# A change to a kernel

A Trainium2 kernel in Tile for eight cores. Each change is traced through the code before it is run; then its result is given, and at the end why.

## The inputs

From the reference program:

~~~python
kernel_name = 'mk_conv_seq_d1_conv_nchw256_3f3193'
~~~

The reference program's inputs, by name, type and shape, before any split over the cores:

~~~text
x: bfloat16 [32, 256, 28, 28]
L0_conv_w_conv1: bfloat16 [256, 256, 4, 3]
L0_conv_w_center: bfloat16 [256, 256, 1, 1]
L0_conv_b_center: bfloat16 [256]
L0_conv_gamma: bfloat16 [256]
L0_conv_beta: bfloat16 [256]
~~~

## The kernel

This version passes the check below.

~~~python
import ml_dtypes
import numpy as np
from concourse import mybir, bass
from concourse.libnrt import PhysicalAddress
from concourse.replica_groups import get_dma_mask_from_physical, logical_to_physical_core_id
BF = mybir.dt.bfloat16
F32 = mybir.dt.float32
ALU = mybir.AluOpType
ACTF = mybir.ActivationFunctionType
ENG = mybir.EngineType
AXX = mybir.AxisListType.X
EPS = 1e-5
NI = 4
HW = 784
def input_shard_spec():
    return {"x": (("core_a", "core_b", "hbm"), None, None, None)}
TAPS = [(-1, 1.0), (1, 1.0), (2, 1.0), (4, 1.0), (5, 1.0), (0, 1 / 2), (3, 1 / 2),
        (7, 1 / 11), (10, 1 / 11), (8, 1 / 11), (11, 1 / 11), (6, 1 / 14), (9, 1 / 14)]
VALID = [(0, 28, 0, 28), (0, 27, 0, 28), (0, 27, 1, 28), (1, 28, 0, 28), (1, 28, 0, 27),
         (0, 28, 0, 27), (0, 28, 1, 28),
         (0, 26, 0, 28), (2, 28, 0, 28), (0, 27, 2, 28), (1, 28, 0, 26), (0, 28, 0, 26), (0, 28, 2, 28)]
SHIFT = [(0, 0), (1, 0), (1, -1), (-1, 0), (-1, 1)]
WBATCH = [(0, 1), (1, 5), (5, 7), (7, 11), (11, 13)]
L0A, L0B, L1A, L1B = [0, 1, 2, 3, 4], [5, 6], [7, 9, 11], [8, 10, 12]
ORDER = L0A + L0B + L1A + L1B
GROUPS = [(0, 64, 2), (64, 64, 2), (128, 64, 2), (192, 32, 4), (224, 32, 4)]
NEAR, FAR = ((1, 1), (4, 2)), ((2, 2), (6, 2))
def kernel(tc, ins, outs):
    nc = tc.nc
    x = ins["x"].rearrange("i c h w -> c i (h w)")
    xi = ins["x"].rearrange("i c h w -> i c (h w)")
    w1 = ins["L0_conv_w_conv1"].rearrange("o c h w -> o c (h w)")
    wc = ins["L0_conv_w_center"]
    out = outs[0].rearrange("i c h w -> i c (h w)")
    sel_np = np.zeros((128, 2, 128), np.float32)
    p = np.arange(128)
    for k, (m, wgt) in enumerate([(64, 1 / 16), (32, 1 / 32)]):
        sel_np[:, k, :] = ((p[:, None] % m) == (p[None, :] % m)) * wgt
    ident_d = nc.inline_tensor(np.eye(128, dtype=np.float32).astype(ml_dtypes.bfloat16))
    sel_d = nc.inline_tensor(sel_np.reshape(128, 256))
    with (
        tc.sbuf_pool(name="sb", bufs=1) as pool,
        tc.psum_pool(name="ps", bufs=1) as pp,
        tc.tile_pool(name="dr", bufs=1, space=bass.MemoryType.DRAM) as dpool,
    ):
        xc = [pool.tile([128, 2, HW], BF, name=f"xc{i}") for i in range(NI)]
        v2 = [pool.tile([128, 2, 29, 28], BF, name=f"v2_{i}") for i in range(NI)]
        S = [[pool.tile([128, 2, VALID[t][1] - VALID[t][0], VALID[t][3] - VALID[t][2]], BF, name=f"s{t}_{i}")
              for i in range(NI)] for t in L1A]
        b32 = [pool.tile([128, 2, 33, 30], BF, name=f"b32_{i}") for i in range(NI)]
        b33 = [pool.tile([128, 2, 30, 30], BF, name=f"b33_{i}") for i in range(NI)]
        b34 = [pool.tile([128, 2, 31, 30], BF, name=f"b34_{i}") for i in range(NI)]
        RX, RXD = 7 * 2 * HW, 8 * HW
        arena = pool.tile([128, RX + RXD + 2], BF, name="arena")
        used = [0]
        def carve(*shape):
            n = int(np.prod(shape))
            v = arena[:, used[0]:used[0] + n]
            used[0] += n
            assert used[0] <= RX + RXD
            if len(shape) == 3:
                v = v.rearrange("p (a b c) -> p a b c", a=shape[0], b=shape[1])
            elif len(shape) == 2:
                v = v.rearrange("p (a b) -> p a b", a=shape[0])
            return v
        h2s = [carve(2, 37, 30) for k in range(2)]
        h5s = [carve(2, 32, 30) for k in range(2)]
        h3 = carve(2, 32, 30)
        wraw = [carve(256, 12) for o in range(2)]
        wcr = carve(2, 256)
        warm = carve(384)
        rx = arena[:, 0:RX].rearrange("p (s q f) -> p s q f", s=7, q=2)
        rxD = arena[:, RX:RX + RXD].rearrange("p (s f) -> p s f", s=8)
        wt = [[pool.tile([128, 2 * (b - a), 128], BF, name=f"wt{o}_{a}") for (a, b) in WBATCH] for o in range(2)]
        ident = pool.tile([128, 128], BF, name="ident")
        sel = pool.tile([128, 2, 128], F32, name="sel")
        ones8 = pool.tile([8, 1], F32, name="ones8")
        zero_t = pool.tile([1, 1], F32, name="zero_t")
        prm = pool.tile([3, 256], BF, name="prm")
        prmx = pool.tile([3, 5, 128], BF, name="prmx")
        par = pool.tile([128, 5, 3], F32, name="par")
        held = [pool.tile([128, 392], F32, name=f"held{k}") for k in range(2)]
        res = [pool.tile([128, 2, HW], BF, name=f"res{g}") for g in range(3)] + [pool.tile([128, 1, HW], BF, name="res3")]
        resD = pool.tile([128, 8, HW], BF, name="resD")
        mvD = pool.tile([128, 8, 2], F32, name="mvD")
        ys = [pool.tile([128, 2, HW], BF, name=f"y{g}") for g in range(2)]
        ys += [ys[0], pool.tile([128, 1, HW], BF, name="y3")]
        rs = [pool.tile([8, 256], F32, name=f"rs{g}") for g in range(4)]
        recv1 = dpool.tile([8, 2, 128, HW], BF, name="recv1")
        recv3 = dpool.tile([8, 128, HW], BF, name="recv3")
        def load_x(i):
            nc.sync.dma_start(out=xc[i][:], in_=x[:, i, :].rearrange("(k p) f -> p k f", p=128))
        def load_w(a, n):
            nc.sync.dma_start(out=wraw[a // 128][a % 128:a % 128 + n], in_=w1[a:a + n])
        nc.sync.dma_start(out=ident[:], in_=ident_d[:, :])
        nc.scalar.dma_start(out=wcr, in_=wc.rearrange("(o p) c h w -> p o (c h w)", p=128))
        load_x(0)
        load_w(0, 64)
        load_x(1)
        load_w(64, 64)
        load_x(2)
        load_x(3)
        for i in (2, 3):
            nc.sync.dma_start(out=v2[i][:, :, 0:28, :].rearrange("p k r c -> p k (r c)"),
                              in_=x[:, i, :].rearrange("(k p) f -> p k f", p=128))
        load_w(128, 128)
        def late_loads():
            for k, nm in enumerate(("gamma", "beta", "b_center")):
                nc.sync.dma_start(out=prm[k:k + 1, :], in_=ins["L0_conv_" + nm].rearrange("(a c) -> a c", a=1))
            nc.sync.dma_start(out=sel[:].rearrange("p a b -> p (a b)"), in_=sel_d[:, :])
            for g, (c0, n, par_imgs) in enumerate(GROUPS):
                for q in range(4 // par_imgs):
                    dst = resD[:, 0, :] if g == 4 else res[g][:, q, :]
                    nc.sync.dma_start(out=dst, in_=xi[par_imgs * q:par_imgs * (q + 1), c0:c0 + n])
        nc.vector.memset(warm, 0.0)
        nc.vector.memset(ones8[:], 1.0)
        nc.vector.memset(zero_t[:], 0.0)
        for k in range(2):
            nc.vector.memset(h2s[k][:, :, 0:4, :], 0.0)
            nc.vector.memset(h2s[k][:, :, 32:37, :], 0.0)
            nc.vector.memset(h2s[k][:, :, 4:32, 0:1], 0.0)
            nc.vector.memset(h5s[k][:, :, 0:2, :], 0.0)
            nc.vector.memset(h5s[k][:, :, 30:32, :], 0.0)
            nc.vector.memset(h5s[k][:, :, 2:30, 28:30], 0.0)
        nc.vector.memset(h3[:, :, 1:2, :], 0.0)
        nc.vector.memset(h3[:, :, 30:32, :], 0.0)
        for i in range(NI):
            nc.vector.memset(b32[i][:, :, 0:2, :], 0.0)
            nc.vector.memset(b32[i][:, :, 31:33, :], 0.0)
        def prep_weights(o, p0, n, batches, tag):
            for bi in batches:
                a, b = WBATCH[bi]
                pt = pp.tile([128, 1024], BF, name="wps", tag=tag, bufs=7 if tag == "conv" else 1)
                k = 0
                for t in range(a, b):
                    for ct in range(2):
                        bn = TAPS[t][0]
                        src = wcr[p0:p0 + n, o, ct * 128:ct * 128 + 128] if bn < 0 else wraw[o][p0:p0 + n, ct * 128:ct * 128 + 128, bn]
                        nc.tensor.transpose(pt[:, k * n:k * n + n], src, ident[p0:p0 + n, p0:p0 + n])
                        k += 1
                nc.scalar.activation(wt[o][bi][:, :, p0:p0 + n], pt[:, 0:k * n].rearrange("p (a b) -> p a b", b=n),
                                     ACTF.Copy, scale=TAPS[a][1])
        def wblk(o, t, ct, c0, n):
            for bi, (a, b) in enumerate(WBATCH):
                if a <= t < b:
                    return wt[o][bi][:, 2 * (t - a) + ct, c0:c0 + n]
        def add(o_, a_, b_):
            nc.vector.tensor_tensor(o_, a_, b_, ALU.add)
        def rows(t):
            return t.rearrange("p k (r c) -> p k r c", c=28)
        def flat(t, a, n):
            return t.rearrange("p k r c -> p k (r c)")[:, :, a:a + n]
        def accumulate(dst, src):
            nc.gpsimd.dma_start(out=dst, in_=src, accum_op=ALU.add)
        def pair_rows(i):
            src = rows(xc[i][:])
            if i < 2:
                nc.gpsimd.tensor_tensor(v2[i][:, :, 1:28, :], src[:, :, 0:27, :], src[:, :, 1:28, :], ALU.add)
                nc.gpsimd.tensor_copy(v2[i][:, :, 0:29:28, :], src[:, :, 0:28:27, :])
            else:
                accumulate(flat(v2[i][:], 28, 756), xc[i][:, :, 0:756])
                nc.gpsimd.tensor_copy(v2[i][:, :, 28, :], src[:, :, 27, :])
        def pool_image(i):
            X = rows(xc[i][:])
            h2, h5 = h2s[i % 2], h5s[i % 2]
            B2, B3, B4 = b32[i], b33[i], b34[i]
            nc.vector.tensor_copy(h2[:, :, 4:32, 1:30:28], X[:, :, :, 0:28:27])
            add(h2[:, :, 4:32, 2:29], X[:, :, :, 0:27], X[:, :, :, 1:28])
            add(h3[:, :, 2:30, 0:28], h2[:, :, 4:32, 0:28], X)
            nc.vector.tensor_copy(h3[:, :, 2:30, 28:30], h2[:, :, 4:32, 28:30])
            add(h5[:, :, 2:30, 0:28], h2[:, :, 4:32, 0:28], h3[:, :, 2:30, 2:30])
            add(B2[:, :, 2:31, :], h3[:, :, 1:30, :], h3[:, :, 2:31, :])
            nc.gpsimd.tensor_tensor(S[0][i][:], B2[:, :, 5:31, 1:29], h5[:, :, 6:32, 0:28], ALU.add)
            add(B3[:], B2[:, :, 1:31, :], h3[:, :, 2:32, :])
            add(B4[:], B2[:, :, 0:31, :], B2[:, :, 2:33, :])
            add(S[1][i][:], B3[:, :, 3:30, 0:26], h2[:, :, 8:35, 0:26])
            late = flat(h2, 8 * 30 + 5, 28 * 30).rearrange("p k (r c) -> p k r c", c=30)[:, :, :, 0:26]
            add(S[2][i][:], B4[:, :, 3:31, 4:30], late)
        def accumulate_maps(i):
            h2, h5 = h2s[i % 2], h5s[i % 2]
            B2, B3, B4 = b32[i], b33[i], b34[i]
            accumulate(flat(B2[:], 2 * 30 + 1, 25 * 30 + 28), flat(h5, 0, 25 * 30 + 28))
            accumulate(flat(B3[:], 4, 26 * 30 + 26), flat(h2, 30 + 5, 26 * 30 + 26))
            accumulate(flat(B4[:], 0, 27 * 30 + 26), flat(h2, 0, 27 * 30 + 26))
        def moving(t, ct, i, r0, r1):
            a, b, c0, c1 = VALID[t]
            if t < 5:
                dy, dx = SHIFT[t]
                return xc[i][:, ct].rearrange("p (r c) -> p r c", c=28)[:, r0 + dy:r1 + dy, c0 + dx:c1 + dx]
            if t == 5:
                return v2[i][:, ct, r0 + 1:r1 + 1, c0 + 1:c1 + 1]
            if t == 6:
                return v2[i][:, ct, r0:r1, c0 - 1:c1 - 1]
            if t == 8:
                return b32[i][:, ct, r0 - a + 2:r1 - a + 2, 1:29]
            if t == 10:
                return b33[i][:, ct, r0 - a:r1 - a, 4:30]
            if t == 12:
                return b34[i][:, ct, r0 - a:r1 - a, 0:26]
            return S[L1A.index(t)][i][:, ct, r0 - a:r1 - a, :]
        def conv_tile():
            return pp.tile([128, 512], F32, name="cps", tag="conv", bufs=7)
        def stat_tile():
            return pp.tile([128, 512], F32, name="sps", tag="stat", bufs=1)
        def conv_taps(ps, g, q, h, taps, js=None):
            c0, n, par_imgs = GROUPS[g]
            for t in taps:
                a, b, x0, x1 = VALID[t]
                r0, r1 = max(a, 14 * h), min(b, 14 * h + 14)
                for ct in range(2):
                    for j in js or range(par_imgs):
                        o_ = ps[j * n:(j + 1) * n, 0:392].rearrange("p (r c) -> p r c", c=28)[:, r0 - 14 * h:r1 - 14 * h, x0:x1]
                        nc.tensor.matmul(o_, lhsT=wblk(c0 // 128, t, ct, c0 % 128, n), rhs=moving(t, ct, q * par_imgs + j, r0, r1),
                                         start=(t == ORDER[0] and ct == 0), stop=(t == ORDER[-1] and ct == 1),
                                         tile_position=(0, j * n))
        with tc.manual_schedule(engines={ENG.PE, ENG.DVE, ENG.Activation, ENG.Pool, ENG.SP}), tc.collective(
                replica_groups=[list(range(8))], sems=15,
                shared_outs=[r[:] for r in rs] + [arena[:, RX + RXD:], resD[:], mvD[:], recv1[:], recv3[:]]) as cc:
            sem_stats = cc.sems[0:4]
            sem_data = [cc.sems[4:6], cc.sems[6:8], cc.sems[8:10], cc.sems[10:12]]
            sem_res, sem_mvD, sem_rawD = cc.sems[12:15]
            def to_rank0(arm, dst, src, sem):
                r = arm.logical % 8
                home = PhysicalAddress.from_phys(logical_to_physical_core_id(arm.logical - r))
                m = get_dma_mask_from_physical(arm.pa.phys, home.phys)
                cc.remote_dma(dst, src, remote_sem=sem, pid=home.pnc, routing_id=home.rid, dma_engine_mask=m)
            def arrivals(arm, sem, runs, times, acquire):
                tot = 0
                for r, n in runs:
                    for k in range(r, r + n):
                        m = get_dma_mask_from_physical(logical_to_physical_core_id(arm.logical + k), arm.pa.phys)
                        tot += bin(m).count("1")
                cc.wait_inc(sem, times * tot, acquire=acquire)
            def moments(mv, st):
                nc.vector.bn_aggr(mv, st[:].rearrange("p a b -> p (a b)"))
                nc.vector.scalar_tensor_tensor(mv[:, 1:2], mv[:, 0:1], mv[:, 0:1], mv[:, 1:2], ALU.mult, ALU.add)
            def send_stats(g):
                mv = pool.tile([128, 2], F32, name=f"mv{g}")
                moments(mv[:], stats[g])
                pr = stat_tile()
                for q in range(2):
                    nc.tensor.matmul(pr[0:1, q * 128:q * 128 + 128], lhsT=mv[:, q:q + 1], rhs=sel[:, g // 3, :], start=True, stop=True)
                row = pool.tile([1, 256], F32, name=f"row{g}")
                nc.scalar.activation(row[:], pr[0:1, 0:256], ACTF.Copy)
                inc = cc.remote_dma_broadcast_einops(rs[g][:], row[:], remote_sem=sem_stats[g], repeat="R p f -> S (R p) f")
                cc.wait_inc(sem_stats[g], inc, acquire=[rs[g][:]])
            def totals(g):
                pt = stat_tile()
                for q in range(2):
                    nc.tensor.matmul(pt[:, q:q + 1], lhsT=rs[g][:, q * 128:q * 128 + 128], rhs=ones8[:], start=True, stop=True)
                return pt
            def coefficients(g, pt):
                tot = pool.tile([128, 8], F32, name=f"tot{g}")
                nc.vector.tensor_copy(tot[:, 0:2], pt[:, 0:2])
                m, e2, var, a, nm, sh = (tot[:, q:q + 1] for q in range(6))
                gamma, beta, bias = (par[:, g, q:q + 1] for q in range(3))
                nc.vector.scalar_tensor_tensor(var, m, m, e2, ALU.mult, ALU.subtract, reverse1=True)
                nc.vector.scalar_tensor_tensor(nm, m, bias, bias, ALU.add, ALU.subtract, reverse1=True)
                nc.vector.tensor_scalar(var, var, 0.0, EPS, ALU.max, ALU.add)
                nc.scalar.activation(var, var, ACTF.Sqrt)
                nc.vector.reciprocal(var, var)
                nc.vector.tensor_tensor(a, var, gamma, ALU.mult)
                nc.vector.scalar_tensor_tensor(sh, nm, a, beta, ALU.mult, ALU.add)
                return a, sh
            def deliver(g):
                c0, n, par_imgs = GROUPS[g]
                nj = 4 // par_imgs
                for arm in tc.SwitchCoreId([ENG.Pool, ENG.SP], n=128):
                    r = arm.logical % 8
                    if r == 0:
                        cc.wait_entry_barrier(synchronizes=[])
                        for i in range(par_imgs):
                            nc.sync.dma_start(out=out[i:4:par_imgs, c0:c0 + n, :].rearrange("q c f -> c q f"),
                                              in_=ys[g][i * n:(i + 1) * n, :, :])
                        for k, runs in enumerate((NEAR, FAR)):
                            if g == 1:
                                acq = [recv1[s:s + m] for s, m in runs]
                            elif g == 3:
                                acq = [recv3[s:s + m] for s, m in runs]
                            else:
                                acq = [rx[:, s - 1:s + m - 1] for s, m in runs]
                            arrivals(arm, sem_data[g][k], runs, 1, acq)
                            for s, m in runs:
                                if g in (1, 3):
                                    src = recv1[s:s + m].rearrange("s q (i c) f -> c (s q i) f", c=n) if g == 1 else \
                                        recv3[s:s + m].rearrange("s (i c) f -> c (s i) f", c=n)
                                    nc.sync.dma_start(out=out[4 * s:4 * (s + m), c0:c0 + n, :].rearrange("m c f -> c m f"), in_=src)
                                else:
                                    for i in range(par_imgs):
                                        nc.sync.dma_start(
                                            out=out[4 * s + i:4 * (s + m):par_imgs, c0:c0 + n, :].rearrange("m c f -> c m f"),
                                            in_=rx[i * n:(i + 1) * n, s - 1:s + m - 1].rearrange("c s q f -> c (s q) f"))
                    else:
                        dst = recv1[r].rearrange("q p f -> p q f") if g == 1 else recv3[r] if g == 3 else rx[:, r - 1]
                        far = any(s <= r < s + m for s, m in FAR)
                        to_rank0(arm, dst, ys[g][:] if nj > 1 else ys[g][:, 0, :], sem_data[g][int(far)])
            def send_to_rank0(*sends):
                for arm in tc.SwitchCoreId([ENG.Pool], n=128):
                    r = arm.logical % 8
                    if r:
                        for dst, src, sem in sends:
                            to_rank0(arm, dst(r), src, sem)
            def close(g):
                a, sh = coefficients(g, totals(g))
                dst = ys[g][:].rearrange("p i f -> p (i f)")
                resid = res[g][:].rearrange("p i f -> p (i f)")
                for k, src in enumerate(srcs[g]):
                    s_ = slice(k * 392, (k + 1) * 392)
                    nc.vector.scalar_tensor_tensor(src, src, a, resid[:, s_], ALU.mult, ALU.add)
                    nc.scalar.activation(dst[:, s_], src, ACTF.Relu, bias=sh)
            def finish_last():
                c0, n, par_imgs = GROUPS[4]
                tot = pool.tile([128, 2], F32, name="totD")
                pt = stat_tile()
                z = [xc[k][:].rearrange("p k f -> p (k f)").bitcast(F32) for k in range(4)]
                everyone = NEAR + FAR
                for arm in tc.SwitchCoreId([ENG.Pool, ENG.SP, ENG.DVE, ENG.Activation, ENG.PE], n=128):
                    if arm.logical % 8:
                        continue
                    cc.wait_entry_barrier(synchronizes=[])
                    arrivals(arm, sem_res, everyone, 1, [resD[:, 1:8, :]])
                    arrivals(arm, sem_mvD, everyone, 1, [mvD[:, 1:8, :]])
                    arrivals(arm, sem_rawD, everyone, 2, [rxD[:, 1:8, :]])
                    nc.vector.tensor_reduce(tot[:], mvD[:].rearrange("p r q -> p q r"), AXX, ALU.add)
                    nc.tensor.matmul(pt[:, 0:2], lhsT=sel[:, 1, :], rhs=tot[:], start=True, stop=True)
                    a, sh = coefficients(4, pt)
                    for s in range(8):
                        nc.vector.scalar_tensor_tensor(z[s % 4], rxD[:, s, :], a, resD[:, s, :], ALU.mult, ALU.add)
                        nc.scalar.activation(rxD[:, s, :], z[s % 4], ACTF.Relu, bias=sh)
                        nc.sync.dma_start(out=out[4 * s:4 * s + 4, c0:c0 + n, :], in_=rxD[:, s, :])
            stats = {g: pool.tile([128, 2 * (4 // GROUPS[g][2]), 6], F32, name=f"st{g}") for g in range(5)}
            srcs = {g: [] for g in range(5)}
            act0 = pool.tile([1, 1], F32, name="act0")
            nc.scalar.activation(act0[:], zero_t[:], ACTF.Sqrt)
            wps = stat_tile()
            for _ in range(9):
                nc.tensor.matmul(wps[:, 0:384], lhsT=warm[:, 0:128], rhs=warm, start=True, stop=True)
            prep_weights(0, 0, 64, [0], "conv")
            pair_rows(0)
            pair_rows(1)
            pool_image(0)
            pair_rows(2)
            pair_rows(3)
            accumulate_maps(0)
            tiles0, tiles1 = [None] * 4, [None] * 4
            QH = [(0, 0), (0, 1), (1, 0), (1, 1)]
            prep_rest = [1, 2, 3, 4]
            prep_weights(0, 0, 64, prep_rest, "conv")
            tiles1[0], tiles1[1] = conv_tile(), conv_tile()
            tiles0 = [conv_tile() for _ in range(4)]
            tiles1[2] = conv_tile()
            for k in (0, 1):
                conv_taps(tiles0[k], 0, *QH[k], L0A)
            for k in (0, 1):
                conv_taps(tiles0[k], 0, *QH[k], L0B)
            prep_weights(0, 64, 64, [0], "stat")
            for k in (2, 3):
                conv_taps(tiles0[k], 0, *QH[k], L0A)
                prep_weights(0, 64, 64, [k - 1], "stat")
            for k in (2, 3):
                conv_taps(tiles0[k], 0, *QH[k], L0B)
                prep_weights(0, 64, 64, [k + 1], "stat")
            late_loads()
            for i in range(1, NI):
                pool_image(i)
                accumulate_maps(i)
            for k in (0, 1, 2):
                conv_taps(tiles1[k], 1, *QH[k], L0A + L0B)
                prep_weights(1, 0, 128, [[0, 2], [1], [3]][k], "stat")
            for g, (c0, n, reps) in enumerate(GROUPS):
                for j in range(reps):
                    nc.scalar.activation(prmx[:, g, j * n:(j + 1) * n], prm[:, c0:c0 + n], ACTF.Copy)
            def finish(g, k, ps):
                nc.vector.bn_stats(stats[g][:, k, :], ps)
                srcs[g].append(ps)
            for k in (0, 1):
                conv_taps(tiles0[k], 0, *QH[k], L1A + L1B)
                finish(0, k, tiles0[k][:, 0:392])
                if k == 0:
                    prep_weights(1, 0, 128, [4], "stat")
                else:
                    ppar = stat_tile()
                    for g in range(5):
                        nc.tensor.matmul(ppar[:, 3 * g:3 * g + 3], lhsT=prmx[:, g, :], rhs=ident[0:3, 0:3], start=True, stop=True)
                    nc.scalar.activation(par[:].rearrange("p a b -> p (a b)"), ppar[:, 0:15], ACTF.Copy)
            send_to_rank0((lambda r: resD[:, r, :], resD[:, 0, :], sem_res))
            for k in (0, 1):
                conv_taps(tiles1[k], 1, *QH[k], L1A + L1B)
                nc.scalar.activation(held[k][:], tiles1[k][:, 0:392], ACTF.Copy)
                if k == 0:
                    for taps in (L1A, L1B):
                        for m in (2, 3):
                            conv_taps(tiles0[m], 0, *QH[m], taps)
                    for m in (2, 3):
                        finish(0, m, tiles0[m][:, 0:392])
            send_stats(0)
            for k in (0, 1):
                finish(1, k, held[k][:])
            conv_taps(tiles1[2], 1, *QH[2], L1A + L1B)
            finish(1, 2, tiles1[2][:, 0:392])
            tiles1[3] = conv_tile()
            conv_taps(tiles1[3], 1, *QH[3], ORDER)
            finish(1, 3, tiles1[3][:, 0:392])
            close(0)
            for g in range(2, 5):
                for k in range(2 * (4 // GROUPS[g][2])):
                    q, h = k // 2, k % 2
                    ps = conv_tile()
                    if k == 0:
                        conv_taps(ps, g, q, h, ORDER[:4])
                        if g == 3:
                            nc.scalar.activation(rx[:, :, 0, 0:1], sel[:, 0, 0:7].unsqueeze(2), ACTF.Copy)
                        send_stats(g - 1)
                        if g != 3:
                            deliver(g - 2)
                        conv_taps(ps, g, q, h, ORDER[4:])
                    elif k == 1:
                        conv_taps(ps, g, q, h, ORDER[:8])
                        close(g - 1)
                        if g == 2:
                            deliver(1)
                        conv_taps(ps, g, q, h, ORDER[8:])
                    else:
                        conv_taps(ps, g, q, h, ORDER)
                    finish(g, k, ps[:, 0:392])
                    if g == 4:
                        if k == 1:
                            moments(mvD[:, 0, :], stats[4])
                            send_to_rank0((lambda r: mvD[:, r, :], mvD[:, 0, :], sem_mvD))
                        piece = slice(392 * k, 392 * k + 392)
                        nc.scalar.activation(rxD[:, 0, piece], ps[:, 0:392], ACTF.Copy)
                        send_to_rank0((lambda r: rxD[:, r, piece], rxD[:, 0, piece], sem_rawD))
            deliver(3)
            finish_last()
~~~

## The check

Each version is built for the chip and then run in the instruction-level simulator with its race detector on. The run must end, and the outputs must be finite and agree with the reference within bounds. A version can fail by a data race, a semaphore race, a deadlock, NaN or inf, wrong values, a read of memory that it has not written, or a refusal by the build. The simulator fills memory that was never written with NaN and refuses most reads of bytes that still belong to an earlier tile. Tile gives a tile its slot at its first write; tiles of one tag take their slots in the order in which the code first writes them, while other ready work may be reordered; a deadlock over slots is found when the kernel is built. The race detector takes semaphore waits and drains, with what follows from them, as order. Queue order serves between TensorE's matmuls and transposes, except in the row-tile case below; on another engine it does not order a compute instruction's write after an earlier compute instruction's read, whatever the distance. It also counts as data races, when nothing orders them, two engines on one PSUM bank and 32-partition quadrant, reads included; two matmuls from different row tiles of one tiling mode into one bank and quadrant; and two Pool instructions in which different Q7 cores both read or both write the same 16 partitions, the cores being counted from each operand's start partition. A wait on an engine's compute instruction covers its earlier compute instructions. Most reads of SBUF or PSUM bytes last written under another tensor's name are refused, padding included.

## Change 1, to the kernel above

~~~diff
--- before.py
+++ after.py
@@ -50,14 +50,14 @@
         b32 = [pool.tile([128, 2, 33, 30], BF, name=f"b32_{i}") for i in range(NI)]
         b33 = [pool.tile([128, 2, 30, 30], BF, name=f"b33_{i}") for i in range(NI)]
         b34 = [pool.tile([128, 2, 31, 30], BF, name=f"b34_{i}") for i in range(NI)]
-        RX, RXD = 7 * 2 * HW, 8 * HW
-        arena = pool.tile([128, RX + RXD + 2], BF, name="arena")
+        RX = 7 * 2 * HW
+        arena = pool.tile([128, 17242], BF, name="arena")
         used = [0]
         def carve(*shape):
             n = int(np.prod(shape))
             v = arena[:, used[0]:used[0] + n]
             used[0] += n
-            assert used[0] <= RX + RXD
+            assert used[0] <= 17240
             if len(shape) == 3:
                 v = v.rearrange("p (a b c) -> p a b c", a=shape[0], b=shape[1])
             elif len(shape) == 2:
@@ -69,8 +69,11 @@
         wraw = [carve(256, 12) for o in range(2)]
         wcr = carve(2, 256)
         warm = carve(384)
-        rx = arena[:, 0:RX].rearrange("p (s q f) -> p s q f", s=7, q=2)
-        rxD = arena[:, RX:RX + RXD].rearrange("p (s f) -> p s f", s=8)
+        last = pool.tile([128, 16, HW], BF, name="last")
+        rx0 = arena[:, 0:RX].rearrange("p (s q f) -> p s q f", s=7, q=2)
+        rx = [rx0, last[:, 1:15, :].rearrange("p (s q) f -> p s q f", q=2), rx0]
+        raw = [last[:, s, :] for s in range(8)]
+        resD = [last[:, 8 + (s - 1) % 8, :] for s in range(8)]
         wt = [[pool.tile([128, 2 * (b - a), 128], BF, name=f"wt{o}_{a}") for (a, b) in WBATCH] for o in range(2)]
         ident = pool.tile([128, 128], BF, name="ident")
         sel = pool.tile([128, 2, 128], F32, name="sel")
@@ -81,12 +84,10 @@
         par = pool.tile([128, 5, 3], F32, name="par")
         held = [pool.tile([128, 392], F32, name=f"held{k}") for k in range(2)]
         res = [pool.tile([128, 2, HW], BF, name=f"res{g}") for g in range(3)] + [pool.tile([128, 1, HW], BF, name="res3")]
-        resD = pool.tile([128, 8, HW], BF, name="resD")
         mvD = pool.tile([128, 8, 2], F32, name="mvD")
         ys = [pool.tile([128, 2, HW], BF, name=f"y{g}") for g in range(2)]
         ys += [ys[0], pool.tile([128, 1, HW], BF, name="y3")]
         rs = [pool.tile([8, 256], F32, name=f"rs{g}") for g in range(4)]
-        recv1 = dpool.tile([8, 2, 128, HW], BF, name="recv1")
         recv3 = dpool.tile([8, 128, HW], BF, name="recv3")
         def load_x(i):
             nc.sync.dma_start(out=xc[i][:], in_=x[:, i, :].rearrange("(k p) f -> p k f", p=128))
@@ -104,13 +105,14 @@
             nc.sync.dma_start(out=v2[i][:, :, 0:28, :].rearrange("p k r c -> p k (r c)"),
                               in_=x[:, i, :].rearrange("(k p) f -> p k f", p=128))
         load_w(128, 128)
+        for k, nm in enumerate(("gamma", "beta", "b_center")):
+            nc.sync.dma_start(out=prm[k:k + 1, :], in_=ins["L0_conv_" + nm].rearrange("(a c) -> a c", a=1))
+        nc.sync.dma_start(out=sel[:].rearrange("p a b -> p (a b)"), in_=sel_d[:, :])
         def late_loads():
-            for k, nm in enumerate(("gamma", "beta", "b_center")):
-                nc.sync.dma_start(out=prm[k:k + 1, :], in_=ins["L0_conv_" + nm].rearrange("(a c) -> a c", a=1))
-            nc.sync.dma_start(out=sel[:].rearrange("p a b -> p (a b)"), in_=sel_d[:, :])
+            nc.vector.memset(res[0][0:1, 0, 0:2], 0.0)
             for g, (c0, n, par_imgs) in enumerate(GROUPS):
                 for q in range(4 // par_imgs):
-                    dst = resD[:, 0, :] if g == 4 else res[g][:, q, :]
+                    dst = resD[0] if g == 4 else res[g][:, q, :]
                     nc.sync.dma_start(out=dst, in_=xi[par_imgs * q:par_imgs * (q + 1), c0:c0 + n])
         nc.vector.memset(warm, 0.0)
         nc.vector.memset(ones8[:], 1.0)
@@ -130,7 +132,7 @@
         def prep_weights(o, p0, n, batches, tag):
             for bi in batches:
                 a, b = WBATCH[bi]
-                pt = pp.tile([128, 1024], BF, name="wps", tag=tag, bufs=7 if tag == "conv" else 1)
+                pt = tag.pop(0) if isinstance(tag, list) else pp.tile([128, 1024], BF, name="wps", tag="stat", bufs=1)
                 k = 0
                 for t in range(a, b):
                     for ct in range(2):
@@ -215,7 +217,7 @@
                                          tile_position=(0, j * n))
         with tc.manual_schedule(engines={ENG.PE, ENG.DVE, ENG.Activation, ENG.Pool, ENG.SP}), tc.collective(
                 replica_groups=[list(range(8))], sems=15,
-                shared_outs=[r[:] for r in rs] + [arena[:, RX + RXD:], resD[:], mvD[:], recv1[:], recv3[:]]) as cc:
+                shared_outs=[r[:] for r in rs] + [arena[:, 17240:], last[:], mvD[:], recv3[:]]) as cc:
             sem_stats = cc.sems[0:4]
             sem_data = [cc.sems[4:6], cc.sems[6:8], cc.sems[8:10], cc.sems[10:12]]
             sem_res, sem_mvD, sem_rawD = cc.sems[12:15]
@@ -235,11 +237,9 @@
                 nc.vector.bn_aggr(mv, st[:].rearrange("p a b -> p (a b)"))
                 nc.vector.scalar_tensor_tensor(mv[:, 1:2], mv[:, 0:1], mv[:, 0:1], mv[:, 1:2], ALU.mult, ALU.add)
             def send_stats(g):
-                mv = pool.tile([128, 2], F32, name=f"mv{g}")
-                moments(mv[:], stats[g])
                 pr = stat_tile()
                 for q in range(2):
-                    nc.tensor.matmul(pr[0:1, q * 128:q * 128 + 128], lhsT=mv[:, q:q + 1], rhs=sel[:, g // 3, :], start=True, stop=True)
+                    nc.tensor.matmul(pr[0:1, q * 128:q * 128 + 128], lhsT=mvs[g][:, q:q + 1], rhs=sel[:, g // 3, :], start=True, stop=True)
                 row = pool.tile([1, 256], F32, name=f"row{g}")
                 nc.scalar.activation(row[:], pr[0:1, 0:256], ACTF.Copy)
                 inc = cc.remote_dma_broadcast_einops(rs[g][:], row[:], remote_sem=sem_stats[g], repeat="R p f -> S (R p) f")
@@ -273,25 +273,22 @@
                             nc.sync.dma_start(out=out[i:4:par_imgs, c0:c0 + n, :].rearrange("q c f -> c q f"),
                                               in_=ys[g][i * n:(i + 1) * n, :, :])
                         for k, runs in enumerate((NEAR, FAR)):
-                            if g == 1:
-                                acq = [recv1[s:s + m] for s, m in runs]
-                            elif g == 3:
+                            if g == 3:
                                 acq = [recv3[s:s + m] for s, m in runs]
                             else:
-                                acq = [rx[:, s - 1:s + m - 1] for s, m in runs]
+                                acq = [rx[g][:, s - 1:s + m - 1] for s, m in runs]
                             arrivals(arm, sem_data[g][k], runs, 1, acq)
                             for s, m in runs:
-                                if g in (1, 3):
-                                    src = recv1[s:s + m].rearrange("s q (i c) f -> c (s q i) f", c=n) if g == 1 else \
-                                        recv3[s:s + m].rearrange("s (i c) f -> c (s i) f", c=n)
+                                if g == 3:
+                                    src = recv3[s:s + m].rearrange("s (i c) f -> c (s i) f", c=n)
                                     nc.sync.dma_start(out=out[4 * s:4 * (s + m), c0:c0 + n, :].rearrange("m c f -> c m f"), in_=src)
                                 else:
                                     for i in range(par_imgs):
                                         nc.sync.dma_start(
                                             out=out[4 * s + i:4 * (s + m):par_imgs, c0:c0 + n, :].rearrange("m c f -> c m f"),
-                                            in_=rx[i * n:(i + 1) * n, s - 1:s + m - 1].rearrange("c s q f -> c (s q) f"))
+                                            in_=rx[g][i * n:(i + 1) * n, s - 1:s + m - 1].rearrange("c s q f -> c (s q) f"))
                     else:
-                        dst = recv1[r].rearrange("q p f -> p q f") if g == 1 else recv3[r] if g == 3 else rx[:, r - 1]
+                        dst = recv3[r] if g == 3 else rx[g][:, r - 1]
                         far = any(s <= r < s + m for s, m in FAR)
                         to_rank0(arm, dst, ys[g][:] if nj > 1 else ys[g][:, 0, :], sem_data[g][int(far)])
             def send_to_rank0(*sends):
@@ -318,24 +315,25 @@
                     if arm.logical % 8:
                         continue
                     cc.wait_entry_barrier(synchronizes=[])
-                    arrivals(arm, sem_res, everyone, 1, [resD[:, 1:8, :]])
+                    arrivals(arm, sem_res, everyone, 1, [last[:, 8:15, :]])
                     arrivals(arm, sem_mvD, everyone, 1, [mvD[:, 1:8, :]])
-                    arrivals(arm, sem_rawD, everyone, 2, [rxD[:, 1:8, :]])
+                    arrivals(arm, sem_rawD, everyone, 2, [last[:, 1:8, :]])
                     nc.vector.tensor_reduce(tot[:], mvD[:].rearrange("p r q -> p q r"), AXX, ALU.add)
                     nc.tensor.matmul(pt[:, 0:2], lhsT=sel[:, 1, :], rhs=tot[:], start=True, stop=True)
                     a, sh = coefficients(4, pt)
                     for s in range(8):
-                        nc.vector.scalar_tensor_tensor(z[s % 4], rxD[:, s, :], a, resD[:, s, :], ALU.mult, ALU.add)
-                        nc.scalar.activation(rxD[:, s, :], z[s % 4], ACTF.Relu, bias=sh)
-                        nc.sync.dma_start(out=out[4 * s:4 * s + 4, c0:c0 + n, :], in_=rxD[:, s, :])
+                        nc.vector.scalar_tensor_tensor(z[s % 4], raw[s], a, resD[s], ALU.mult, ALU.add)
+                        nc.scalar.activation(raw[s], z[s % 4], ACTF.Relu, bias=sh)
+                        nc.sync.dma_start(out=out[4 * s:4 * s + 4, c0:c0 + n, :], in_=raw[s])
             stats = {g: pool.tile([128, 2 * (4 // GROUPS[g][2]), 6], F32, name=f"st{g}") for g in range(5)}
             srcs = {g: [] for g in range(5)}
+            mvs = [pool.tile([128, 2], F32, name=f"mv{g}") for g in range(4)] + [mvD[:, 0, :]]
             act0 = pool.tile([1, 1], F32, name="act0")
             nc.scalar.activation(act0[:], zero_t[:], ACTF.Sqrt)
             wps = stat_tile()
             for _ in range(9):
                 nc.tensor.matmul(wps[:, 0:384], lhsT=warm[:, 0:128], rhs=warm, start=True, stop=True)
-            prep_weights(0, 0, 64, [0], "conv")
+            prep_weights(0, 0, 64, [0], [pp.tile([128, 1024], BF, name="wps", tag="conv", bufs=7)])
             pair_rows(0)
             pair_rows(1)
             pool_image(0)
@@ -344,13 +342,17 @@
             accumulate_maps(0)
             tiles0, tiles1 = [None] * 4, [None] * 4
             QH = [(0, 0), (0, 1), (1, 0), (1, 1)]
-            prep_rest = [1, 2, 3, 4]
-            prep_weights(0, 0, 64, prep_rest, "conv")
+            wp = [pp.tile([128, 1024], BF, name="wps", tag="conv", bufs=7) for _ in range(4)]
             tiles1[0], tiles1[1] = conv_tile(), conv_tile()
             tiles0 = [conv_tile() for _ in range(4)]
             tiles1[2] = conv_tile()
-            for k in (0, 1):
-                conv_taps(tiles0[k], 0, *QH[k], L0A)
+            prep_weights(0, 0, 64, [1, 2], wp[0:2])
+            for k in (0, 1):
+                conv_taps(tiles0[k], 0, *QH[k], [0], js=[0])
+            prep_weights(0, 0, 64, [3, 4], wp[2:4])
+            for k in (0, 1):
+                conv_taps(tiles0[k], 0, *QH[k], [0], js=[1])
+                conv_taps(tiles0[k], 0, *QH[k], L0A[1:])
             for k in (0, 1):
                 conv_taps(tiles0[k], 0, *QH[k], L0B)
             prep_weights(0, 64, 64, [0], "stat")
@@ -360,10 +362,10 @@
             for k in (2, 3):
                 conv_taps(tiles0[k], 0, *QH[k], L0B)
                 prep_weights(0, 64, 64, [k + 1], "stat")
-            late_loads()
             for i in range(1, NI):
                 pool_image(i)
                 accumulate_maps(i)
+            late_loads()
             for k in (0, 1, 2):
                 conv_taps(tiles1[k], 1, *QH[k], L0A + L0B)
                 prep_weights(1, 0, 128, [[0, 2], [1], [3]][k], "stat")
@@ -373,6 +375,8 @@
             def finish(g, k, ps):
                 nc.vector.bn_stats(stats[g][:, k, :], ps)
                 srcs[g].append(ps)
+                if len(srcs[g]) == stats[g].shape[1]:
+                    moments(mvs[g][:, 0:2], stats[g])
             for k in (0, 1):
                 conv_taps(tiles0[k], 0, *QH[k], L1A + L1B)
                 finish(0, k, tiles0[k][:, 0:392])
@@ -383,7 +387,6 @@
                     for g in range(5):
                         nc.tensor.matmul(ppar[:, 3 * g:3 * g + 3], lhsT=prmx[:, g, :], rhs=ident[0:3, 0:3], start=True, stop=True)
                     nc.scalar.activation(par[:].rearrange("p a b -> p (a b)"), ppar[:, 0:15], ACTF.Copy)
-            send_to_rank0((lambda r: resD[:, r, :], resD[:, 0, :], sem_res))
             for k in (0, 1):
                 conv_taps(tiles1[k], 1, *QH[k], L1A + L1B)
                 nc.scalar.activation(held[k][:], tiles1[k][:, 0:392], ACTF.Copy)
@@ -409,7 +412,8 @@
                     if k == 0:
                         conv_taps(ps, g, q, h, ORDER[:4])
                         if g == 3:
-                            nc.scalar.activation(rx[:, :, 0, 0:1], sel[:, 0, 0:7].unsqueeze(2), ACTF.Copy)
+                            nc.scalar.activation(rx0[:, :, 0, 0:1], sel[:, 0, 0:7].unsqueeze(2), ACTF.Copy)
+                            nc.scalar.activation(rx[1][:, :, 0, 0:1], sel[:, 0, 0:7].unsqueeze(2), ACTF.Copy)
                         send_stats(g - 1)
                         if g != 3:
                             deliver(g - 2)
@@ -419,16 +423,18 @@
                         close(g - 1)
                         if g == 2:
                             deliver(1)
+                        elif g == 3:
+                            nc.scalar.activation(resD[0][:, 0:1], resD[0][:, 0:1], ACTF.Copy)
+                            send_to_rank0((lambda r: resD[r], resD[0], sem_res))
                         conv_taps(ps, g, q, h, ORDER[8:])
                     else:
                         conv_taps(ps, g, q, h, ORDER)
                     finish(g, k, ps[:, 0:392])
                     if g == 4:
                         if k == 1:
-                            moments(mvD[:, 0, :], stats[4])
                             send_to_rank0((lambda r: mvD[:, r, :], mvD[:, 0, :], sem_mvD))
                         piece = slice(392 * k, 392 * k + 392)
-                        nc.scalar.activation(rxD[:, 0, piece], ps[:, 0:392], ACTF.Copy)
-                        send_to_rank0((lambda r: rxD[:, r, piece], rxD[:, 0, piece], sem_rawD))
+                        nc.scalar.activation(raw[0][:, piece], ps[:, 0:392], ACTF.Copy)
+                        send_to_rank0((lambda r: raw[r][:, piece], raw[0][:, piece], sem_rawD))
             deliver(3)
             finish_last()
~~~

### Trace

1. Hunks in order.
   - `arena` is `[128, 17242]` and the carve bound is 17240.
   - A new tile `last` `[128,16,784]` holds `rx[1]` (slots 1..14), `raw[s]` (slot s) and `resD[s]` (slot 8+(s-1)%8). `rx0` stays in the arena. The old `resD`, `rxD` and `recv1` go.
   - The `prm` and `sel` loads move earlier. `late_loads` gains a DVE memset on `res[0]` and is called after the pool images.
   - `prep_weights` can take PSUM tiles from a list (tag "conv", 7 slots).
   - `shared_outs` names `last[:]` and `arena[:, 17240:]`.
   - `moments` moves from `send_stats` into `finish`, and `mvs` is made up front.
   - `deliver(1)` targets SBUF `rx[1]`. `finish_last` reads `raw` and `resD`.
   - Tap 0 of `tiles0[0..1]` is issued per image through `js`.
   - ACT gains a write to `rx[1]` at g=3, k=0. The `sem_res` send moves to g=3, k=1, after an ACT copy of one `resD[0]` column.

2. Carve sum: h2s 2·2220=4440, h5s 2·1920=3840 (8280), h3 1920 (10200), wraw 2·3072 (16344), wcr 512 (16856), warm 384 (17240). The assert holds with equality. `rx0` is columns 0..10975, in range. Columns 17240..17241 remain for the shared slice.

3. Does SBUF still fit? Bytes per partition, each tile padded to 32: xc 12544; v2 4·3264=13056 (25600); S 4·8640=34560 (60160); b32 15872 (76032); b33 14464 (90496); b34 14976 (105472); arena 34496 (139968); last 25088 (165056); wt 13312 (178368); ident 256 and sel 1024 (179648); ones8 and zero_t 64 (179712); prm 512 and prmx 1280 (181504); par 64 (181568); held 3136 (184704); res 10976 (195680); mvD 64 (195744); ys 7840 (203584); rs 4096 (207680); stats 416 (208096); mv 128 and act0 32 (208256); rows 4096 (212352); tot and totD 192 (212544). The Trainium skill's SBUF page gives 224 KiB active less 16 KiB of descriptor scratch, 212992 bytes. That leaves a few hundred bytes. It fits, narrowly; any hidden allocation by the builder is not printed.

4. Slot map of `last`: `resD[0]` is slot 15, `resD[1..7]` slots 8..14, `raw[0]` slot 0, `raw[1..7]` slots 1..7. `rx[1][:, r-1]` is slots 2r-1 and 2r: r=1 gives 1,2; r=4 gives 7,8; r=7 gives 13,14. Local slots 0 and 15 are never remote targets. Slots 1..14 on rank 0 are used twice: first by group 1 outputs, then by residuals and raw values.

5. Question: can a second-use remote write land while rank 0 still reads `rx[1]`? On rank 0, `deliver(1)` (g=2, k=1) waits on `sem_data[1]`, then SP DMAs read `rx[g][i * n:(i + 1) * n, s - 1:s + m - 1]` for i=0,1 and runs (1,1),(4,2),(2,2),(6,2), which cover all of 1..7. At g=3, k=0 ACT writes `rx[1][:, :, 0, 0:1]`: column 0 of the even-q slot for all seven ranks on 128 partitions. Every one of those DMAs read such a byte, so ACT waits for all eight.
   Then `send_stats(2)` copies `row2` on ACT, later in that engine, and the broadcast waits for it. All ranks wait on `sem_stats[2]` before reading `rs[2]`.

6. Does the sender's residual DMA follow that wait? On rank r at g=3, k=1, `close(2)` runs `totals(2)` from `rs[2]`, then DVE, then ACT Relu with `bias=sh`. After it, ACT executes `nc.scalar.activation(resD[0][:, 0:1], resD[0][:, 0:1], ACTF.Copy)`. The Pool send reads `resD[0]`, hence waits on that ACT instruction, and a wait on a compute instruction covers the engine's earlier compute instructions. The chain is rank 0 DMA reads, ACT write, row2, `sem_stats[2]`, Relu, Copy, Pool send. ACT is listed in `manual_schedule`, so its program order stands. The ACT touches in slots 9, 11, 13 also precede `row2`. Closed by the quoted Copy.

7. The raw sends at g=4 read `raw[0][:, piece]`, written by ACT after that Copy in ACT order. Pool waits on ACT, so writes to rank 0 slots 1..7 are ordered the same way. Both pieces carry one increment set each; `arrivals(..., everyone, 2, ...)` still matches. `sem_res` has one send per rank and `times` 1. `sem_data[1]` has the same senders and runs as before.

8. First writes in `last` on rank 0: slots 1..14 have no local access before group 1 data. Data sent by `deliver(1)` follows `close(1)`, thus the stats of every rank. Slot 15 is loaded by `late_loads` under the same tile, before the ACT Copy. `finish_last` acquires slots 8..14 and 1..7; slots 0 and 15 are local. No unwritten byte is read.

9. Is the second use of `rx0` still ordered? The ACT write to `rx0[:, :, 0, 0:1]` is kept, and `deliver(2)` is at g=4. The first use covers h2s, h5s, h3 and part of `wraw[0]`. Their readers feed group 0 convolutions on all four images, whose `bn_stats` precede `mvs[0]` and `row0`. Moving `moments` keeps that chain.

10. Could the added waits cycle? Rank 0's `row2` needs group 1 arrivals. Senders issue these after `close(1)`, which needs `sem_stats[1]`. Nothing there waits on `sem_stats[2]`. No cycle.

11. PSUM "conv" slots in first-write order: wps0→0, wp0→1, wp1→2, tiles0[0]→3, tiles0[1]→4, wp2→5, wp3→6. tiles0[2], tiles0[3] and tiles1[0] take 0, 1, 2 after ACT evacuates them. tiles1[1] needs a slot while 3 and 4 are live until `close(0)`: under strict rotation it would wait on slot 3. The allocator takes any free slot, so 5 and 6 serve tiles1[1] and tiles1[2]. Strict rotation would also have jammed tiles1[3] in the earlier version, ahead of `close(0)`; the two `held` copies free its slot here. Seven tiles are live, no more.

12. Tap 0 split: `js=[0]` writes partitions 0..63 from image 0, `js=[1]` 64..127 from image 1. Each has `start` on ct 0 over all 28×14 columns. The Trainium skill's PSUM page puts the clear at bank times written quadrants, so the second start leaves quadrants 0 and 1 alone. Tap 0 needs batch 0, already prepared; taps 1..4 need batch 1, from `wp[0:2]`. `pop(0)` matches two batches per list.

13. `finish`: `stats[g].shape[1]` is 4 for groups 0..2 and 2 for 3..4; `srcs[g]` reaches it at the last tile. `mvs[4]` is `mvD[:, 0, :]`, filled before the k=1 send. `send_stats` reads `mvs[0..3]` only.

14. `late_loads`: the memset of `res[0][0:1, 0, 0:2]` is overwritten by the SP load (write after write, tracked). The memset does not wait on SP's later loads. `prm` and `sel` are loaded before any reader. `deliver` evaluates `rx[g]` only for g 0, 1, 2. Output order for group 1 is image 4s+2q+i, matching `ys[1]`.

15. No fault is found. The riskiest access is the remote write of `resD` into slots 8..14 of rank 0; the ACT touch of `rx[1]` before `send_stats(2)`, together with the sender's ACT Copy, closes it. The remaining doubt is the narrow SBUF margin. The forecast is a pass.

Verdict before the run: it passes the check (chance of passing: 80 in 100).

### Result

The version passed the check.

## Why change 1 passed

A near version failed with a data race:

~~~text
concourse.bass_interp.WorkerRaceCondition: Worker process crashed during simulation: 1 (exit code 1)
Worker 1 raised bass_rust.RaceCondition: Multi-core race on last_137: prior op issued by core 7, current op issued by core 7 (detected on core 0)
WRITE(last_137) without proper synchronization with prior op WRITE(last_137) that updates collective_7_88 to 48, but this WRITE only waited on collective_7_88 >= 0.
[cut]
~~~

From that version to this one:

~~~diff
--- before.py
+++ after.py
@@ -425,4 +425,5 @@
                             deliver(1)
                         elif g == 3:
+                            nc.scalar.activation(resD[0][:, 0:1], resD[0][:, 0:1], ACTF.Copy)
                             send_to_rank0((lambda r: resD[r], resD[0], sem_res))
                         conv_taps(ps, g, q, h, ORDER[8:])
~~~

The weakest place is the second use of `last` on rank 0. `rx[1]` fills slots 1 to 14 with group 1 outputs, and `resD[r]` later lands in slots 8 to 14. Without the line that the near version lacks, the residual push reads only bytes loaded by SP, so nothing ties it to the end of the group 1 traffic.

The message fits this: core 7 writes `last` twice, and the second write waited on the collective semaphore only for 0. The pair is `rx[1][:, 6]`, slots 13 and 14, then `resD[7]`, slot 14: core 7's two raw sends go to disjoint halves of slot 7, so slot 14 holds the only bytes that core 7 writes twice.

`nc.scalar.activation(resD[0][:, 0:1], resD[0][:, 0:1], ACTF.Copy)` makes the push wait on ACT, and a wait on an engine's compute instruction covers its earlier compute instructions. On rank 0 ACT writes `rx[1][:, :, 0, 0:1]` only after the eight output DMAs, which follow the arrivals named in `acquire`, then copies `row2`. `cc.wait_inc` holds the buffer's users, so each core's read of `rs[2]` carries the order to its Relu, then to the Copy. The deciding rule is the check's: waits and drains, with what follows from them, order; between two remote writes into the same bytes, issue order alone does not. The Trainium skill's DMA page likewise says that DMAs through one engine are not ordered.

On a chip. No chip run of this version is shown, and a pass in the simulator leaves that open.

The trace in hindsight. The forecast was right. Step 6 decided it: it named the Copy as the line that ties the residual push to the `sem_stats[2]` chain, and step 5 built rank 0's half of that chain. One sentence of step 9 is false: the transposes that read the upper 64 partitions of `wraw[0]` feed group 1, not group 0. They are TensorE instructions earlier than group 0's last matmuls, so a wait on those covers them and the step's conclusion stands. The slot map, the eight DMAs and the SBUF sum of 212544 bytes recount correctly. Step 11 rested partly on a guess about the allocator, "The allocator takes any free slot", supported by an argument from the passing version. The result settles for the build and simulator that the tiles fit, which step 3 left open over hidden allocation, and that the PSUM slots do not deadlock; it prints neither the margin nor the slot numbers.

To carry over. When one buffer on a receiving core takes remote writes twice, check that the second sender's source depends on an instruction ordered after the receiver's last read of the first data. A source loaded early by DMA gives no such order.
